# A change to a kernel

A Trainium2 kernel in Tile. Each change is traced through the code before it is run; then its result is given, and at the end why.

## The inputs

From the reference program:

~~~python
kernel_name = 'mk_seq_postln_d2_jaxref_r8_93d863'
~~~

The reference program's inputs, by name, type and shape:

~~~text
L0_attn_x: float32 [16, 512, 128]
L0_attn_Wq: float32 [128, 128]
L0_attn_Wk: float32 [128, 128]
L0_attn_Wv: float32 [256, 128]
L0_attn_Wg: float32 [256, 128]
L0_attn_Wo: float32 [128, 256]
L0_attn_g_norm_w: float32 [64]
L0_ffn_router_kernel_DE: float32 [128, 8]
L0_ffn_kernel_gating_EDF: float32 [8, 128, 256]
L0_ffn_kernel_up_EDF: float32 [8, 128, 256]
L0_ffn_kernel_down_EFD: float32 [8, 256, 128]
L1_attn_Wq: float32 [8, 16, 16]
L1_attn_Wk: float32 [8, 16, 16]
L1_attn_Wv: float32 [8, 16, 16]
L1_attn_W1: float32 [128, 128]
L1_attn_W2: float32 [128, 128]
L1_attn_gn_w: float32 [128]
L1_attn_gn_b: float32 [128]
L1_ffn_Wg: float32 [128, 8]
L1_ffn_W1: float32 [8, 128, 512]
L1_ffn_W3: float32 [8, 128, 512]
L1_ffn_W2: float32 [8, 512, 128]
~~~

## The kernel

This version passes the check below. Parts that the changes do not touch are left out, as marked.

~~~python
import math
from collections import deque
from contextlib import ExitStack, nullcontext
from functools import partial
import concourse.bass as bass
import concourse.tile as tile
from concourse import mybir
from concourse._compat import with_exitstack
F32 = mybir.dt.float32
I32 = mybir.dt.int32
U32 = mybir.dt.uint32
AF = mybir.ActivationFunctionType
ALU = mybir.AluOpType
AX = mybir.AxisListType
PSUM = bass.MemoryType.PSUM
P = 128
EPS = 1e-5
GUESS = float(0x5F3759DF)
E = 8
W = 3
YG = 3
STEPS = 26, 23
AHEAD = 3
PARTS = ((2, 4, 4), (6,)), ((3, 3, 4), (2, 2), (2,))
WAITS = "for indirect DMAs"
BK = 128
H0, DK0, DV0 = 4, 32, 64
H1, D1 = 8, 16
_COLS = {}
def _region(B, T):
    return BK + max(sum(parts) for layer in PARTS for parts in layer) * T
def _blocks(parts, T):
    n, blocks = 0, []
    for i, part in enumerate(parts):
        n += part * T * 2 // BK
        blocks.append(n + (E - 1 if i == len(parts) - 1 else 1 - E) - sum(blocks))
    assert min(blocks) > 0 and max(blocks) <= 64
    return blocks
def _layout(T):
    nc_ = T // P
    at = 0
# ... lines 42 to 69 left out
    def col(name):
        a, b = _COLS[name]
        return c[:, a:b]
# ... lines 73 to 78 left out
    half = DK0 // 2
# ... lines 80 to 128 left out
):
    nc = tc.nc
    B, T, D = x.shape
    C = T // P
# ... lines 133 to 135 left out
    RS = _region(B, T)
    assert all(sum(sum(parts) for parts in layer) == B for layer in PARTS)
    wp = ctx.enter_context(tc.tile_pool(name="wp", bufs=1))
    dp = ctx.enter_context(tc.tile_pool(name="dp", bufs=1, space=bass.MemoryType.DRAM))
    xp = ctx.enter_context(tc.tile_pool(name="xp", bufs=2))
    ap = ctx.enter_context(tc.tile_pool(name="ap", bufs=2))
    sp = ctx.enter_context(tc.tile_pool(name="sp", bufs=2))
    gp = ctx.enter_context(tc.tile_pool(name="gp", bufs=2))
    bp = ctx.enter_context(tc.tile_pool(name="bp", bufs=3))
    ps_g = ctx.enter_context(tc.tile_pool(name="ps_g", bufs=3, space=PSUM))
    ps_o = ctx.enter_context(tc.tile_pool(name="ps_o", bufs=1, space=PSUM))
    ps_a = ctx.enter_context(tc.tile_pool(name="ps_a", bufs=4, space=PSUM))
    def load_xT(b):
        t = xp.tile([P, T], F32, bufs=W + 1, tag="xT0", name=f"xT0_{b}")
        nc.sync.dma_start(out=t, in_=xT_in[b])
        return t
    cs = wp.tile([P, consts.shape[1]], F32, name="cs")
    nc.scalar.dma_start(out=cs, in_=consts)
    xTs = {b: load_xT(b) for b in range(W)}
    def const(name):
        a, b = _COLS[name]
        return cs[:, a:b]
    def loaded(name, src, shape):
        t = wp.tile(shape, F32, name=name)
        nc.sync.dma_start(out=t, in_=src)
        return t
# ... lines 162 to 167 left out
    w1_sb = loaded("w1_sb", w1, [P, D])
# ... lines 169 to 176 left out
    zeros = wp.tile([P, D], F32, name="zeros")
    nc.gpsimd.memset(zeros, 0.0)
    kept = {}
    for l in range(2):
        for b in range(B):
            kept[l, b] = dp.tile([P, C * D], F32, name=f"kept_{l}_{b}")
# ... lines 183 to 185 left out
    def depends(later, earlier, reason):
        tc.add_manual_dep(
            later.ins,
            earlier.ins.name,
            mybir.DependencyInfo(mybir.DependencyClass.Sync, mybir.DependencyReason.DATA),
            reason=reason,
        )
    def mark(instruction):
        marks.append(instruction)
    def move(now=False):
        if not moves or not (marks or now):
            return
        begun = moves.popleft()()
        if marks:
            depends(begun, marks[-1], "paced by the other engines")
            marks.clear()
    def psum_a(name):
        return ps_a.tile([P, 512], F32, tag="psa", name=name)
    def transposed(src, name, tag, bufs=2):
        pt = psum_a(f"pt_{name}")
        for c in range(C):
            nc.tensor.transpose(pt[:, bass.ts(c, P)], src[:, c, :], ident)
        t = xp.tile([P, T], F32, bufs=bufs, tag=tag, name=name)
        mark(nc.scalar.copy(t, pt))
        return t
    def inv_std(var, shape, scale, name):
        n = shape[1]
        for k in shape[2:]:
            n *= k
        hv = sp.tile([P, n], F32, tag=f"hv{n}", name=f"hv_{name}")
        nc.vector.tensor_scalar(hv, var, -0.5 * scale, -0.5 * EPS, ALU.mult, ALU.add)
        rs = sp.tile([P, n], F32, tag=f"rs{n}", name=f"rs_{name}")
        nc.vector.tensor_scalar(
            rs.bitcast(I32), hv.bitcast(I32), -0.5, GUESS - 2.0**30 - 2.0**22, ALU.mult, ALU.add
        )
        t = sp.tile([P, n], F32, tag=f"rt{n}", name=f"rt_{name}")
        for _ in range(3):
            nc.vector.tensor_tensor(t, rs, rs, ALU.mult)
            nc.vector.tensor_tensor(t, t, hv, ALU.mult)
            nc.vector.scalar_tensor_tensor(rs, t, 1.5, rs, ALU.add, ALU.mult)
        return rs
    def layernorm(r, name, tag, bufs=2):
        stats = sp.tile([P, C, nc.vector.BN_STATS_DIM], F32, tag="stats", name=f"st_{name}")
        mv = sp.tile([P, C, nc.vector.BN_AGGR_DIM], F32, tag="mv", name=f"mv_{name}")
        for c in range(C):
            nc.vector.bn_stats(stats[:, c, :], r[:, c, :])
        for c in range(C):
            nc.vector.bn_aggr(mv[:, c, :], stats[:, c, :])
        rs = inv_std(mv[:, :, 1], [P, C], 1.0, name)
        nb = sp.tile([P, C], F32, tag="nb", name=f"nb_{name}")
        nc.vector.scalar_tensor_tensor(nb, mv[:, :, 0], -1.0, rs, ALU.mult, ALU.mult)
        yield
        y = xp.tile([P, C, D], F32, tag=tag, name=name, bufs=bufs)
        for c in range(C):
            nc.scalar.activation(
                y[:, c, :], r[:, c, :], AF.Identity, bias=nb[:, c : c + 1], scale=rs[:, c : c + 1]
            )
        return y
    class Group:
        def __init__(self, l, g, begin):
# ... lines 246 to 250 left out
            self.rows = dp.tile([E * RS, D], F32, name=f"rin_{self.name}")
            self.results = dp.tile([sum(self.counts) * BK, D], F32, name=f"rout_{self.name}")
# ... lines 253 to 257 left out
            def own(shape, name, dtype=F32):
                return gp.tile(shape, dtype, bufs=1, tag=f"{name}{self.name}", name=f"{name}_{self.name}")
            self.own = own
            self.two, self.slot = own(shape, "two"), own(shape, "slot")
            self.w, self.place = own(shape, "gw"), own(shape, "place", I32)
            self.used = const("first")
            self.puts = []
            self.routed = 0
# ... lines 266 to 268 left out
    def route(b, xt, xT, router, softmax_first, group, name):
        S = [P, C, E]
        k = b - group.begin
        mm = sp.tile([P, 2, C, E], F32, tag="mm", name=f"mm_{name}")
        pl = psum_a(f"pl_{name}")
        for c in range(C):
            nc.tensor.matmul(
                pl[:, c * E : (c + 1) * E], xT[:, bass.ts(c, P)], router, start=True, stop=True
            )
        lg = sp.tile(S, F32, tag="lg", name=f"lg_{name}")
        nc.vector.tensor_copy(lg, pl[:, : C * E].rearrange("p (c e) -> p c e", e=E))
        yield
        top = sp.tile(S, F32, tag="top8", name=f"top_{name}")
        whose = sp.tile(S, U32, tag="whose", name=f"whose_{name}")
# ... lines 283 to 289 left out
        nc.vector.tensor_tensor(
            mm.rearrange("p k c e -> p (k c) e"),
            const("number")[:, None, :].to_broadcast([P, 2 * C, E]),
            two.rearrange("p k c -> p (k c)")[:, :, None].to_broadcast([P, 2 * C, E]),
            ALU.is_equal,
        )
        ms = sp.tile(S, F32, tag="ms", name=f"ms_{name}")
        nc.vector.tensor_tensor(ms, mm[:, 0], mm[:, 1], ALU.add)
        pc = psum_a(f"pc_{name}")
        nc.tensor.matmul(pc[:, : C * E], causal, ms, start=True, stop=True)
        nc.tensor.matmul(
            pc[:, C * E : 2 * C * E],
            const("ones"),
            ms.rearrange("p c e -> p e c"),
            start=True,
            stop=True,
        )
        yield
        run = sp.tile([P, E, C + 1], F32, tag="run", name=f"run_{name}")
# ... lines 309 to 312 left out
        upto = sp.tile([P, E, C + 1], F32, tag="upto", name=f"upto_{name}")
        nc.vector.tensor_tensor_scan(
            upto.rearrange("p e c -> p (e c)"),
            const("reset"),
            run.rearrange("p e c -> p (e c)"),
            0.0,
# ... lines 319 to 322 left out
        group.routed += 1
        group.since[k] = len(group.runs)
        row = sp.tile(S, F32, tag="row", name=f"row_{name}")
        nc.vector.tensor_tensor(
# ... lines 327 to 331 left out
        pick = sp.tile([P, 2, C, E], F32, tag="pick", name=f"pick_{name}")
        nc.vector.tensor_tensor(
            pick.rearrange("p k c e -> p k (c e)"),
            mm.rearrange("p k c e -> p k (c e)"),
            row.rearrange("p c e -> p (c e)")[:, None, :].to_broadcast([P, 2, C * E]),
            ALU.mult,
        )
        nc.vector.tensor_reduce(group.slot[:, k], pick, AX.X, ALU.add)
        at = sp.tile([P, 2 * C], I32, bufs=4, tag="at", name=f"at_{name}")
        nc.vector.tensor_copy(at, group.slot[:, k].rearrange("p k c -> p (k c)"))
        def put(n):
            moved = nc.gpsimd.indirect_dma_start(
                out=group.rows,
                out_offset=bass.IndirectOffsetOnAxis(ap=at[:, n : n + 1], axis=0),
                in_=xt[:, n % C, :],
                in_offset=None,
# ... lines 348 to 353 left out
            return moved
        moves.extend(partial(put, n) for n in range(2 * C))
        yield
        dif = sp.tile([P, C], F32, tag="dif", name=f"dif_{name}")
        if softmax_first:
            z = sp.tile(S, F32, tag="z", name=f"z_{name}")
            nc.vector.tensor_tensor(z, top, top[:, :, 0:1].to_broadcast(S), ALU.subtract)
            th = sp.tile(S, F32, tag="th", name=f"th_{name}")
            nc.scalar.activation(th, z, AF.Tanh, scale=0.5)
            yield
            den = sp.tile(S, F32, tag="den", name=f"den_{name}")
            nc.vector.tensor_scalar(den, th, -1.0, 1.0, ALU.mult, ALU.add)
            rec = sp.tile(S, F32, tag="rec", name=f"rec_{name}")
            nc.vector.reciprocal(rec, den)
            ex = sp.tile(S, F32, tag="ex", name=f"ex_{name}")
            nc.vector.scalar_tensor_tensor(ex, th, 1.0, rec, ALU.add, ALU.mult)
            total = sp.tile([P, C], F32, tag="total", name=f"total_{name}")
            nc.vector.tensor_reduce(total, ex, AX.X, ALU.add)
            rtot = sp.tile([P, C], F32, tag="rtot", name=f"rtot_{name}")
# ... lines 373 to 376 left out
        td = sp.tile([P, C], F32, tag="td", name=f"td_{name}")
        nc.scalar.activation(td, dif, AF.Tanh, scale=0.5)
        yield
        nc.vector.tensor_scalar(group.w[:, k, 0], td, -0.5, 0.5, ALU.mult, ALU.add)
        nc.vector.tensor_scalar(group.w[:, k, 1], td, 0.5, 0.5, ALU.mult, ALU.add)
    def sort(group):
        part = len(group.runs)
        last = part == len(group.parts) - 1
        blocks = group.counts[part]
        n = f"{group.name}_{part}"
        first, blk = const("first"), const("blk")
        done = group.runs[-1][1] if part else None
        def small(name):
            return sp.tile([P, E], F32, tag=name, name=f"{name}_{n}")
        count = small("count")
        nc.vector.tensor_tensor(count, group.used, first, ALU.subtract)
        most = group.size * T // BK
        some = [P, E, most]
        if last:
            reach = count
# ... lines 397 to 399 left out
        gt = sp.tile(some, F32, bufs=1, tag="pos", name=f"gtn_{n}")
        nc.vector.tensor_tensor(
            gt,
            reach[:, :, None].to_broadcast(some),
            blk[:, None, :most].to_broadcast(some),
            ALU.is_gt,
        )
# ... lines 407 to 412 left out
        end = small("end")
        nc.vector.tensor_tensor_scan(end, const("ones")[:, :E], size, 0.0, ALU.mult, ALU.add)
        begin = small("begin")
        nc.vector.tensor_tensor(begin, end, size, ALU.subtract)
        at = const("blkp")
        mine = small("mine")
        nc.vector.tensor_scalar(mine, begin, at, None, ALU.is_le)
# ... lines 420 to 429 left out
        bt = sp.tile([P, 2], F32, tag="bt", name=f"bt_{n}")
        nc.vector.tensor_reduce(bt[:, 0:1], start, AX.X, ALU.add)
        nc.vector.tensor_tensor(mine, mine, const("e128"), ALU.mult)
        nc.vector.tensor_reduce(bt[:, 1:2], mine, AX.X, ALU.add)
        pb = psum_a(f"pb_{n}")[:1, : 2 * P].rearrange("o (k p) -> o k p", p=P)
        for k in range(2):
            nc.tensor.matmul(pb[:, k], bt[:, k : k + 1], ident, start=True, stop=True)
        table = gp.tile([1, 2, 64], I32, tag="blocks", name=f"blocks_{n}")
        nc.vector.tensor_copy(table, pb[:, :, :64])
        here = BK * sum(group.counts[:part])
        away = group.own([P, E], f"away{part}")
        nc.vector.scalar_tensor_tensor(away, begin, float(here - 1), first, ALU.add, ALU.subtract)
        if part:
            nc.vector.tensor_tensor(away, away, done, ALU.subtract)
        now = None
        if not last:
            now = group.own([P, E], f"done{part}")
            nc.vector.tensor_scalar(now, begin, -1.0, float(BK * blocks), ALU.mult, ALU.add)
# ... lines 448 to 450 left out
        else:
            all_ = size
            if part:
                all_ = small("all")
                nc.vector.tensor_tensor(all_, size, done, ALU.add)
            from_ = group.own([P, E], "from")
            nc.vector.scalar_tensor_tensor(from_, all_, float(1 - BK), first, ALU.add, ALU.add)
            late = group.own([P, E], "late")
# ... lines 459 to 462 left out
    def places(group):
        first = const("first")
        steps = []
        for i in range(1, len(group.runs)):
            n = f"{group.name}_{i}"
            at = group.own([P, E], f"at{i}")
# ... lines 469 to 474 left out
        while k < group.size:
            m = 1
            while m < 4 and k + m < group.size and group.since[k + m] == group.since[k]:
                m += 1
            n, some, R = f"{group.name}_{k}", slice(k, k + m), m * 2 * C
            each = [P, R, E]
            def wide(v):
                return v[:, None, :].to_broadcast(each)
            def flat(v):
                return v[:, some].rearrange("p b k c -> p (b k c)")
            def deep(v):
                return v[:, :, None].to_broadcast(each)
            slot = flat(group.slot)
            pos = sp.tile(each, F32, bufs=1, tag="pos", name=f"pos_{n}")
            add = sp.tile(each, F32, bufs=1, tag="addp", name=f"addp_{n}")
# ... lines 490 to 497 left out
            nc.vector.tensor_tensor(
                add, wide(const("number")), deep(flat(group.two)), ALU.is_equal
            )
            nc.vector.tensor_tensor(pos, pos, add, ALU.mult)
            sum_ = sp.tile([P, R], F32, tag="addr", name=f"addr_{n}")
# ... lines 503 to 506 left out
    def scores(banks, kT, qT):
        n = len(banks[0])
        for i in range(n):
            for r in range(4):
                nc.tensor.matmul(banks[r][i], kT(r, i), qT(r, i), start=True, stop=True)
    def masked(sc, r, bank):
        return nc.vector.tensor_tensor(
            sc[:, r],
            bank.rearrange("p (c t) -> p c t", t=P),
            causal[:, None, :].to_broadcast([P, C, P]),
            ALU.mult,
        )
    def spill(l, b, t):
        nc.scalar.dma_start(out=kept[l, b], in_=t.rearrange("p c d -> p (c d)"))
    wvc = wp.tile([P, D], F32, name="wvc")
    pwv = psum_a("pwv")[:, :D]
    nc.tensor.matmul(pwv, w_v1T_sb, const("cent"), start=True, stop=True)
    nc.vector.tensor_copy(wvc, pwv)
    vs = []
    for k in range(2):
        v = wp.tile([P, C, H1 // 2, 3, D1], F32, name=f"vs_{k}")
        nc.gpsimd.memset(v.rearrange("p c g s e -> p (c g) s e")[:, :, 1], 0.0)
        vs.append(v)
    def attention0(b, xT, group):
        n = f"a0_{b}"
        v = ap.tile([P, C, HV0], F32, tag="v", name=f"v_{n}")
        sg = ap.tile([P, C, HV0], F32, tag="g", name=f"sg_{n}")
        qk = ap.tile([P, C, 2 * P], F32, tag="qk", name=f"qk_{n}")
        qkT = ap.tile([P, 2, T], F32, tag="qkT", name=f"qkT_{n}")
        half = DK0 // 2
        shape = [P, 2 * H0, 2, half]
        for c in range(C):
            lhsT = xT[:, bass.ts(c, P)]
            pa = psum_a(f"pa_{n}_{c}")
            nc.tensor.matmul(pa[:, : 2 * P], lhsT, w_in0_sb[:, : 2 * P], start=True, stop=True)
            pb = psum_a(f"pb_{n}_{c}")
            nc.tensor.matmul(pb, lhsT, w_in0_sb[:, 2 * P :], start=True, stop=True)
            src = pa[:, : 2 * P].rearrange("p (g s i) -> p g s i", s=2, i=half)
            qa = ap.tile(shape, F32, bufs=1, tag="qa", name=f"qa_{n}_{c}")
            qb = ap.tile(shape, F32, bufs=1, tag="qb", name=f"qb_{n}_{c}")
            nc.vector.tensor_tensor(qa, src, cos[:, c, :, None, :].to_broadcast(shape), ALU.mult)
            nc.vector.tensor_tensor(
                qb, src[:, :, ::-1, :], sin[:, c].rearrange("p g (s i) -> p g s i", s=2), ALU.mult
            )
            nc.scalar.copy(v[:, c], pb[:, :HV0])
            mark(nc.scalar.activation(sg[:, c], pb[:, HV0:], AF.Silu))
            nc.vector.tensor_tensor(
                qk[:, c],
                qa.rearrange("p g s i -> p (g s i)"),
                qb.rearrange("p g s i -> p (g s i)"),
# ... lines 557 to 559 left out
            if c % 2:
                pq = psum_a(f"pq_{n}_{c}").rearrange("p (a c t) -> p a c t", a=2, t=P)
                for i in range(2):
                    for j in range(2):
                        nc.tensor.transpose(pq[:, j, i], qk[:, c - 1 + i, bass.ts(j, P)], ident)
                nc.scalar.copy(qkT[:, :, (c - 1) * P : (c + 1) * P], pq.rearrange("p a c t -> p a (c t)"))
                yield
        pk = psum_a(f"pk_{n}")[:, : (C - 1) * DV0].rearrange("p (c e) -> p c e", e=DV0)
        for c in range(C - 1):
            for h in range(H0):
                rows = slice(h * DK0, (h + 1) * DK0)
                nc.tensor.matmul(
                    pk[rows, c:],
                    qk[:, c, P + h * DK0 : P + (h + 1) * DK0],
                    v[:, c, None, h * DV0 : (h + 1) * DV0].to_broadcast([P, C - 1 - c, DV0]),
                    start=c == 0,
                    stop=c == C - 2,
                )
        st = ap.tile([P, C - 1, H0, DV0], F32, tag="st", name=f"st_{n}")
        nc.vector.tensor_tensor(
            st,
            pk[:, :, None, :].to_broadcast([P, C - 1, H0, DV0]),
            const("hm0")[:, None, :, None].to_broadcast([P, C - 1, H0, DV0]),
            ALU.mult,
        )
        yield
        banks = [psum_a(f"psc_{n}_{h}") for h in range(H0)]
        scores(
            [[k[:, bass.ts(c, P)] for c in range(C)] for k in banks],
            lambda h, c: qkT[h * DK0 : (h + 1) * DK0, 1, bass.ts(c, P)],
            lambda h, c: qkT[h * DK0 : (h + 1) * DK0, 0, bass.ts(c, P)],
        )
        sc = ap.tile([P, H0, C, P], F32, tag="sc", name=f"sc_{n}")
        for h in range(H0):
            mark(masked(sc, h, banks[h]))
        yield
        og = ap.tile([P, C, HV0], F32, tag="og", name=f"og_{n}")
        sq = ap.tile([P, C, HV0], F32, tag="qk", name=f"sq_{n}")
        ss = sp.tile([P, C * H0], F32, tag="ss", name=f"ss_{n}")
        for c in range(C):
            po = psum_a(f"po_{n}_{c}")
            if c:
                nc.tensor.matmul(
                    po[:, :HV0],
                    qkT[:, 0, bass.ts(c, P)],
                    st[:, c - 1].rearrange("p h e -> p (h e)"),
                    start=True,
                    stop=False,
                )
            for h in range(H0):
                nc.tensor.matmul(
                    po[:, h * DV0 : (h + 1) * DV0],
                    sc[:, h, c],
                    v[:, c, h * DV0 : (h + 1) * DV0],
                    start=c == 0,
                    stop=c == 0 or h == H0 - 1,
                )
            nc.scalar.activation(sq[:, c], po[:, :HV0], AF.Square)
            mark(nc.vector.tensor_tensor(og[:, c, :], po[:, :HV0], sg[:, c], ALU.mult))
            yield
        if b + W < B:
            xTs[b + W] = load_xT(b + W)
        nc.vector.tensor_reduce(ss, sq.rearrange("p c (h e) -> p (c h) e", e=DV0), AX.X, ALU.add)
        rs = inv_std(ss, [P, C * H0], 1.0 / DV0, n)
        heads = og.rearrange("p c (h e) -> p (c h) e", e=DV0)
        nc.vector.tensor_tensor(
            heads, heads, rs[:, :, None].to_broadcast([P, C * H0, DV0]), ALU.mult
        )
        yield
        onT = ap.tile([P, 2, T], F32, tag="qkT", name=f"onT_{n}")
        for j in range(2):
            pt = psum_a(f"pon_{n}_{j}")
            for c in range(C):
                nc.tensor.transpose(pt[:, bass.ts(c, P)], og[:, c, bass.ts(j, P)], ident)
            mark(nc.scalar.copy(onT[:, j], pt))
            yield
        py = psum_a(f"py_{n}")
        for c in range(C):
            at = bass.ts(c, P)
            nc.tensor.matmul(py[:, at], xT[:, at], ident, start=True, stop=False)
            for j in range(2):
                nc.tensor.matmul(py[:, at], onT[:, j, at], w_o0_sb[:, j, :], start=False, stop=j == 1)
        r = ap.tile([P, C, D], F32, bufs=1, tag="r", name=f"r_{n}")
        mark(nc.scalar.copy(r.rearrange("p c d -> p (c d)"), py))
        yield
        x1 = yield from layernorm(r, f"x1_{b}", "xr", 4)
        spill(0, b, x1)
        yield
        x1T = transposed(x1, f"x1T_{b}", "xlT")
        yield
        yield from route(b, x1, x1T, router0_sb, True, group, f"f0_{b}")
    def attention1(b, xt, group):
        n = f"a1_{b}"
        xT = transposed(xt, f"xT_{n}", "xT1")
        yield
        qkT = ap.tile([P, 2, T], F32, tag="qkT", name=f"qkT_{n}")
        for j, decay in enumerate(("dq1", "dk1")):
            pa = psum_a(f"pa_{n}_{j}")
            nc.tensor.matmul(pa, w_in1_sb[:, bass.ts(j, P)], xT, start=True, stop=True)
            nc.vector.tensor_tensor(qkT[:, j], pa, const(decay), ALU.mult)
        v = vs[b % 2]
        pv = psum_a(f"pv_{n}")
        for c in range(C):
            nc.tensor.matmul(pv[:, bass.ts(c, P)], xT[:, bass.ts(c, P)], wvc, start=True, stop=True)
        nc.scalar.copy(
            v.rearrange("p c g s e -> p (c g) s e")[:, :, ::2],
            pv.rearrange("p (g s e) -> p g s e", s=2, e=D1),
        )
        yield
        pg = psum_a(f"pg_{n}")
        nc.tensor.matmul(pg, w1_sb, xT, start=True, stop=True)
        kg = ap.tile([P, 2, T], F32, tag="v", name=f"kg_{n}")
        k, sg = kg[:, 0], kg[:, 1]
        nc.scalar.activation(sg, pg, AF.Silu)
        pt = psum_a(f"ptk_{n}")
        for c in range(C - 1):
            nc.tensor.transpose(pt[:, bass.ts(c, P)], qkT[:, 1, bass.ts(c, P)], ident)
        nc.scalar.copy(k[:, : (C - 1) * P], pt[:, : (C - 1) * P])
        kk = ap.tile([P, 2, T], F32, tag="g", name=f"kk_{n}")
        for j, which in enumerate(("even", "odd")):
            nc.scalar.activation(kk[:, j], qkT[:, 1], AF.Copy, scale=const(which))
        yield
        o = ap.tile([P, 2, T], F32, tag="og", name=f"o_{n}")
        oT, sq = o[:, 0], o[:, 1]
        for half in range(2):
            banks = [psum_a(f"psc_{n}_{half}_{r}") for r in range(4)]
            scores(
                [[k_[:, bass.ts(i, P)] for i in range(4)] for k_ in banks],
                lambda r, i: kk[r * 32 : (r + 1) * 32, i // 2, bass.ts(half * 2 + i % 2, P)],
                lambda r, i: qkT[r * 32 : (r + 1) * 32, 0, bass.ts(half * 2 + i % 2, P)],
            )
            sc = ap.tile([P, 4, C, P], F32, tag="sc", name=f"sc_{n}_{half}")
            for r in range(4):
                mark(masked(sc, r, banks[r]))
            yield
            if not half:
                pk = psum_a(f"pk_{n}")[:, : (C - 1) * P].rearrange("p (c e) -> p c e", e=P)
                for c in range(C - 1):
                    for i in range(c + 1):
                        nc.tensor.matmul(
                            pk[:, c].rearrange("p (g s e) -> p g s e", s=2, e=D1),
                            k[:, bass.ts(i, P)],
                            v[:, i, :, ::2],
                            start=i == 0,
                            stop=i == c,
                        )
                st = ap.tile([P, C - 1, P], F32, tag="st", name=f"st_{n}")
                nc.vector.tensor_tensor(
                    st, pk, const("sm1")[:, None, :].to_broadcast([P, C - 1, P]), ALU.mult
                )
                yield
            po = psum_a(f"po_{n}_{half}")
            for i in range(2):
                c = half * 2 + i
                if c:
                    nc.tensor.matmul(
                        po[:, bass.ts(i, P)], st[:, c - 1], qkT[:, 0, bass.ts(c, P)], start=True, stop=False
                    )
                for j in range(2):
                    for r in range(4):
                        pair = v[:, c, r].rearrange("p s e -> p (s e)")
                        nc.tensor.matmul(
                            po[r * 32 : (r + 1) * 32, bass.ts(i, P)],
                            pair[:, j * D1 : j * D1 + 32],
                            sc[:, r, j * 2 + i],
                            start=c == 0 and j == 0,
                            stop=j == 1,
                        )
            at = slice(half * 2 * P, (half + 1) * 2 * P)
            nc.scalar.copy(oT[:, at], po[:, : 2 * P])
            mark(nc.scalar.activation(sq[:, at], po[:, : 2 * P], AF.Square))
            yield
        pw = psum_a(f"pw_{n}")[:, : C * H1]
        for c in range(C):
            nc.tensor.matmul(
                pw[:, c * H1 : (c + 1) * H1], sq[:, bass.ts(c, P)], const("hm1"), start=True, stop=True
            )
        rs = inv_std(pw, [P, C * H1], 1.0 / D1, n)
        wide = [P, C * H1, D1]
        nc.scalar.copy(sq.rearrange("p (g e) -> p g e", e=D1), rs[:, :, None].to_broadcast(wide))
        yield
        pr = psum_a(f"pr_{n}")
        for c in range(C):
            nc.tensor.matmul(
                pr[:, bass.ts(c, P)],
                sq[:, bass.ts(c, P)],
                ident,
                start=True,
                stop=True,
            )
        nc.vector.scalar_tensor_tensor(oT, oT, gnw1_sb, pr, ALU.mult, ALU.mult)
        nc.vector.scalar_tensor_tensor(oT, oT, gnb1_sb, sg, ALU.add, ALU.add)
        yield
        py = psum_a(f"py_{n}")
        for c in range(C):
            nc.tensor.matmul(
                py[:, bass.ts(c, P)], oT[:, bass.ts(c, P)], w2_sb, start=True, stop=True
            )
        r = ap.tile([P, C, D], F32, bufs=1, tag="r", name=f"r_{n}")
        mark(nc.vector.tensor_tensor(r, py.rearrange("p (c d) -> p c d", d=D), xt, ALU.add))
        yield
        x3 = yield from layernorm(r, f"x3_{b}", "xr", 4)
        spill(1, b, x3)
        yield
        x3T = transposed(x3, f"x3T_{b}", "xlT")
        yield
        yield from route(b, x3, x3T, router1_sb, False, group, f"f1_{b}")
    def experts(group, part, table, blocks, puts):
        ex, nf = ((ex0, NF0), (ex1, NF1))[group.layer]
        F = nf * P
        base = sum(group.counts[:part])
        def place(at, most):
            return nc.values_load(
                at,
                engines=[mybir.EngineType.SP],
                min_val=0,
                max_val=most,
                skip_runtime_bounds_check_because="sums of counts that are bounded by the shapes",
            )
        def load(i):
            n = f"{group.name}_{part}_{i}"
            with tc.issue_after(loads[-2].ins) if len(loads) > 1 else nullcontext():
                row = place(table[:1, 0, i : i + 1], E * RS - BK)
                wrow = place(table[:1, 1, i : i + 1], (E - 1) * P)
            xb = bp.tile([P, D], F32, bufs=4, tag="xb", name=f"xb_{n}")
# ... lines 785 to 787 left out
            tc.declare_no_dep(
                begun.ins, group=f"rows_{group.name}", keep=[p.ins for p in puts], reason="later rows"
            )
            tc.add_to_no_dep_group(f"reads_{group.name}", begun.ins)
            w = bp.tile([P, 2 * F], F32, bufs=4, tag="w", name=f"w_{n}")
            nc.sync.dma_start(out=w, in_=ex[bass.ds(wrow, P), : 2 * F])
            wd = bp.tile([P, F], F32, bufs=6, tag="wd", name=f"wd_{n}")
            loads.append(nc.sync.dma_start(out=wd, in_=ex[bass.ds(wrow, P), 2 * F :]))
            return xb, w, wd
        def turn(some):
            n = f"{group.name}_{part}_{some[0]}"
            m = len(some)
            if jobs or any(slots):
                pt = ps_o.tile([P, m, BK], F32, tag="pso", name=f"pt_{n}")
            else:
                pt = psum_a(f"pt_{n}")[:, : m * BK].rearrange("p (k r) -> p k r", r=BK)
            for k, i in enumerate(some):
                nc.tensor.transpose(pt[:, k], loaded_[i][0], ident)
            xbT = bp.tile([P, m, BK], F32, bufs=2, tag="xbT", name=f"xbT_{n}")
            nc.scalar.copy(xbT, pt)
            for k, i in enumerate(some):
                turned[i] = xbT[:, k]
        def up(some):
            n = f"{group.name}_{part}_{some[0]}"
            shape = [P, len(some) * nf, BK]
            h = bp.tile(shape, F32, bufs=4, tag="h", name=f"h_{n}")
            sg = bp.tile(shape, F32, bufs=2, tag="sg", name=f"sg_{n}")
            banks = []
            for k in range(2):
                bank = ps_g.tile(shape, F32, tag="psg", name=f"pgu_{n}_{k}")
                for m, i in enumerate(some):
                    for f in range(nf):
                        nc.tensor.matmul(
                            bank[:, m * nf + f],
                            loaded_[i][1][:, k * F + f * P : k * F + (f + 1) * P],
                            turned[i],
                            start=True,
                            stop=True,
                        )
                banks.append(bank)
            mark(nc.scalar.activation(sg, banks[0], AF.Silu))
            nc.vector.tensor_tensor(h, sg, banks[1], ALU.mult)
            for m, i in enumerate(some):
                done[i] = h[:, m * nf : (m + 1) * nf]
        def down(some):
            n = f"{group.name}_{part}_{some[0]}"
            py = ps_o.tile([P, len(some), D], F32, tag="pso", name=f"py_{n}")
            for m, i in enumerate(some):
                wd, h = loaded_.pop(i)[2], done.pop(i)
                for f in range(nf):
                    nc.tensor.matmul(
                        py[:, m], h[:, f], wd[:, f * P : (f + 1) * P], start=f == 0, stop=f == nf - 1
                    )
            yb = bp.tile([P, len(some), D], F32, bufs=3, tag="yb", name=f"yb_{n}")
            mark(nc.scalar.copy(yb, py))
            at = group.results[(base + some[0]) * BK : (base + some[-1] + 1) * BK]
            nc.scalar.dma_start(out=at.rearrange("(k p) d -> p k d", p=BK), in_=yb)
        loaded_, turned, done = {}, {}, {}
        fill = 4 // nf
        pairs = [tuple(range(i, min(i + 2, blocks))) for i in range(0, blocks, 2)]
        for k in range(-2, len(pairs) + 1):
            if k + 2 < len(pairs):
                for i in pairs[k + 2]:
                    loaded_[i] = load(i)
            if 0 <= k + 1 < len(pairs):
                turn(pairs[k + 1])
            if 0 <= k < len(pairs):
                for m in range(0, len(pairs[k]), fill):
                    up(pairs[k][m : m + fill])
                    yield
# ... lines 858 to 860 left out
    def gather(l, b):
# ... lines 862 to 864 left out
        y = ap.tile([P, 2, C, D], F32, bufs=YG, tag="yg", name=f"yg_{l}_{b}")
        rows = y.rearrange("p k c d -> p (k c) d")
        here = [0]
        def get(n):
            here[0] += 1
            return nc.gpsimd.indirect_dma_start(
                out=rows[:, n],
                out_offset=None,
                in_=group.results,
                in_offset=bass.IndirectOffsetOnAxis(ap=place[:, n : n + 1], axis=0),
            )
        moves.extend(partial(get, n) for n in range(2 * C))
        xt = xp.tile([P, C, D], F32, bufs=YG + 1, tag="xk", name=f"xk_{l}_{b}")
        nc.sync.dma_start(out=xt.rearrange("p c d -> p (c d)"), in_=kept[l, b])
        return y, xt, here
    def combined(l, b, tag):
        group, name = groups[l, b], f"c{l}_{b}"
        k = b - group.begin
        while gathered[l, b][2][0] < 2 * C:
            yield WAITS
        y, xt, _ = gathered.pop((l, b))
        flat = y.rearrange("p k c d -> p (k c) d")
        w = group.w[:, k].rearrange("p k c -> p (k c)")
        tc.keep_in_program_order(
            nc.vector.tensor_tensor(
                flat, flat, w[:, :, None].to_broadcast([P, 2 * C, D]), ALU.mult
            )
        )
# ... lines 893 to 895 left out
        yield
        return (yield from layernorm(r, f"y_{name}", tag, 4))
    groups = {}
    part_of = {}
    for l in range(2):
        b = 0
        for g, parts in enumerate(PARTS[l]):
            begin = b
            for i, part in enumerate(parts):
                for _ in range(part):
                    part_of[l, b] = (l, g, i), begin
# ... lines 907 to 909 left out
    def fetch():
        for l, most in ((0, 2), (1, 1 if jobs else YG)):
            b = fetched[l]
            held = sum(1 for k, _ in gathered if k == l)
            if b < B and groups.get((l, b)) in ready and held < most:
                gathered[l, b] = gather(l, b)
                fetched[l] += 1
    def attention(l, b):
        group = groups[l, b]
        if l == 0:
            yield from attention0(b, xTs.pop(b), group)
        else:
            while (0, b) not in gathered:
                yield WAITS
            x2 = yield from combined(0, b, "x2")
            yield
            yield from attention1(b, x2, group)
    def final(group):
        for b in range(group.begin, group.begin + group.size):
            while (1, b) not in gathered:
                yield
            y = yield from combined(1, b, "x2")
            yield
            nc.scalar.dma_start(out=out[b].rearrange("(c p) d -> p c d", p=P), in_=y)
            yield
    jobs = [(l, b) for l in range(2) for b in range(B)]
    left = {}
    for part, _ in part_of.values():
        left[part] = left.get(part, 0) + 1
    queue, finals = [], []
    ready = set()
    fetched = [0, 0]
    def work(group, part, table, blocks, need):
        while len(group.puts) < need:
            yield
        last = part == len(group.parts) - 1
        others = places(group) if last else iter(())
        for _ in experts(group, part, table, blocks, group.puts[:need]):
# ... lines 948 to 951 left out
        if last:
            ready.add(group)
            if group.layer == 1:
                finals.append((0, final(group)))
    def step(some):
        if some and next(some[0][1], some) is some:
            some.pop(0)
    slots = [None] * W
    steps = 0
    owed, rate = 0.0, 0.0
    todo = 0
    while jobs or any(slots) or queue or finals:
        moved = held = False
        for k in range(W):
            if slots[k] is None and jobs and steps >= k * STEPS[0] / W:
                l, b = jobs[0]
                if l == 0 or groups[0, b] in ready:
                    jobs.pop(0)
                    if (l, b) not in groups:
                        (_, g, _), begin = part_of[l, b]
                        group = Group(l, g, begin)
# ... lines 973 to 975 left out
                else:
                    held = True
            if slots[k] is None:
                continue
            moved = True
            steps += 1
            move()
            (l, b), gen = slots[k]
            got = next(gen, slots)
            if got is WAITS:
                move(now=True)
            if got is slots:
                slots[k] = None
                part, _ = part_of[l, b]
                left[part] -= 1
                if not left[part]:
                    group = groups[l, b]
                    i, table, blocks, need = sort(group)
# ... lines 994 to 996 left out
            owed += rate
            while queue and owed >= 1.0:
                owed -= 1.0
                todo -= 1
                step(queue)
            if not queue:
                owed, todo = 0.0, 0
        if held:
            step(queue)
            todo -= 1
        if not moved:
            for _ in range(2):
                step(queue)
                move(now=True)
        fetch()
        step(finals)
_OUT = "out_dram"
def kernel(**inputs):
    import numpy as np
    import concourse.bacc as bacc
    from concourse.bass_utils import run_bass_kernel_spmd
    a = {k: np.asarray(v) for k, v in inputs.items()}
    def c(v):
        return np.ascontiguousarray(v)
    def blocks(w):
        full = np.zeros((H1 * D1, H1 * D1), w.dtype)
        for h in range(H1):
            full[h * D1 : (h + 1) * D1, h * D1 : (h + 1) * D1] = w[h]
        return full
    def experts(gating, up, down):
        n, f, d = down.shape
        down = down.reshape(n, f // P, P, d).transpose(0, 2, 1, 3).reshape(n, P, f // P * d)
        return np.concatenate([gating, up, down], axis=2).reshape(n * P, -1)
    x = a["L0_attn_x"]
    B, T, D = x.shape
    arrays = {
        "x": c(x),
        "xT": c(x.transpose(0, 2, 1)),
        "w_in0": c(
            np.concatenate(
# ... lines 1037 to 1065 left out
    args = [
        nc.dram_tensor(k, v.shape, mybir.dt.from_np(v.dtype), kind="ExternalInput").ap()
        for k, v in arrays.items()
    ]
    args.append(nc.dram_tensor(_OUT, (B, T, D), F32, kind="ExternalOutput").ap())
# ... lines 1071 to 1075 left out
~~~

## The check

Each version is built for the chip and then run in the instruction-level simulator with its race detector on. The run must end, and the outputs must be finite and agree with the reference within bounds. A version can fail by a data race, a semaphore race, a deadlock, NaN or inf, wrong values, a read of memory that it has not written, or a refusal by the build. The simulator fills memory that was never written with NaN and refuses most reads of bytes that still belong to an earlier tile. Tile gives a tile its slot at its first write; tiles of one tag take their slots in the order in which the code first writes them, while other ready work may be reordered; a deadlock over slots is found when the kernel is built. The race detector takes semaphore waits and drains, with what follows from them, as order. Queue order serves between TensorE's matmuls and transposes, except in the row-tile case below; on another engine it does not order a compute instruction's write after an earlier compute instruction's read, whatever the distance. It also counts as data races, when nothing orders them, two engines on one PSUM bank and 32-partition quadrant, reads included; two matmuls from different row tiles of one tiling mode into one bank and quadrant; and two Pool instructions in which different Q7 cores both read or both write the same 16 partitions, the cores being counted from each operand's start partition. A wait on an engine's compute instruction covers its earlier compute instructions. Most reads of SBUF or PSUM bytes last written under another tensor's name are refused, padding included.

## Change 1, to the kernel above

~~~diff
--- before.py
+++ after.py
@@ -652,11 +652,17 @@
         n = f"a1_{b}"
         xT = transposed(xt, f"xT_{n}", "xT1")
         yield
-        qkT = ap.tile([P, 2, T], F32, tag="qkT", name=f"qkT_{n}")
+        kg = ap.tile([P, 2, T], F32, tag="v", name=f"kg_{n}")
+        k, sg = kg[:, 0], kg[:, 1]
+        pg = psum_a(f"pg_{n}")
+        nc.tensor.matmul(pg, w1_sb, xT, start=True, stop=True)
+        nc.scalar.activation(sg, pg, AF.Silu)
+        qkT = ap.tile([P, 2, T], F32, tag="g", name=f"qkT_{n}")
         for j, decay in enumerate(("dq1", "dk1")):
             pa = psum_a(f"pa_{n}_{j}")
             nc.tensor.matmul(pa, w_in1_sb[:, bass.ts(j, P)], xT, start=True, stop=True)
             nc.vector.tensor_tensor(qkT[:, j], pa, const(decay), ALU.mult)
+        yield
         v = vs[b % 2]
         pv = psum_a(f"pv_{n}")
         for c in range(C):
@@ -665,19 +671,29 @@
             v.rearrange("p c g s e -> p (c g) s e")[:, :, ::2],
             pv.rearrange("p (g s e) -> p g s e", s=2, e=D1),
         )
-        yield
-        pg = psum_a(f"pg_{n}")
-        nc.tensor.matmul(pg, w1_sb, xT, start=True, stop=True)
-        kg = ap.tile([P, 2, T], F32, tag="v", name=f"kg_{n}")
-        k, sg = kg[:, 0], kg[:, 1]
-        nc.scalar.activation(sg, pg, AF.Silu)
+        kk = ap.tile([P, 2, T], F32, tag="qkT", name=f"kk_{n}")
+        for j, which in enumerate(("even", "odd")):
+            nc.scalar.activation(kk[:, j], qkT[:, 1], AF.Copy, scale=const(which))
+        yield
         pt = psum_a(f"ptk_{n}")
         for c in range(C - 1):
             nc.tensor.transpose(pt[:, bass.ts(c, P)], qkT[:, 1, bass.ts(c, P)], ident)
         nc.scalar.copy(k[:, : (C - 1) * P], pt[:, : (C - 1) * P])
-        kk = ap.tile([P, 2, T], F32, tag="g", name=f"kk_{n}")
-        for j, which in enumerate(("even", "odd")):
-            nc.scalar.activation(kk[:, j], qkT[:, 1], AF.Copy, scale=const(which))
+        yield
+        pk = psum_a(f"pk_{n}")[:, : (C - 1) * P].rearrange("p (c e) -> p c e", e=P)
+        for c in range(C - 1):
+            for i in range(c + 1):
+                nc.tensor.matmul(
+                    pk[:, c].rearrange("p (g s e) -> p g s e", s=2, e=D1),
+                    k[:, bass.ts(i, P)],
+                    v[:, i, :, ::2],
+                    start=i == 0,
+                    stop=i == c,
+                )
+        st = ap.tile([P, C - 1, P], F32, tag="st", name=f"st_{n}")
+        nc.vector.tensor_tensor(
+            st, pk, const("sm1")[:, None, :].to_broadcast([P, C - 1, P]), ALU.mult
+        )
         yield
         o = ap.tile([P, 2, T], F32, tag="og", name=f"o_{n}")
         oT, sq = o[:, 0], o[:, 1]
@@ -692,22 +708,6 @@
             for r in range(4):
                 mark(masked(sc, r, banks[r]))
             yield
-            if not half:
-                pk = psum_a(f"pk_{n}")[:, : (C - 1) * P].rearrange("p (c e) -> p c e", e=P)
-                for c in range(C - 1):
-                    for i in range(c + 1):
-                        nc.tensor.matmul(
-                            pk[:, c].rearrange("p (g s e) -> p g s e", s=2, e=D1),
-                            k[:, bass.ts(i, P)],
-                            v[:, i, :, ::2],
-                            start=i == 0,
-                            stop=i == c,
-                        )
-                st = ap.tile([P, C - 1, P], F32, tag="st", name=f"st_{n}")
-                nc.vector.tensor_tensor(
-                    st, pk, const("sm1")[:, None, :].to_broadcast([P, C - 1, P]), ALU.mult
-                )
-                yield
             po = psum_a(f"po_{n}_{half}")
             for i in range(2):
                 c = half * 2 + i
@@ -932,7 +932,10 @@
             yield
             nc.scalar.dma_start(out=out[b].rearrange("(c p) d -> p c d", p=P), in_=y)
             yield
-    jobs = [(l, b) for l in range(2) for b in range(B)]
+    jobs = [(0, b) for b in range(sum(PARTS[0][0]) + W)]
+    later = [(0, b) for b in range(len(jobs), B)], [(1, b) for b in range(B)]
+    while any(later):
+        jobs.extend(some.pop(0) for some in later[::-1] if some)
     left = {}
     for part, _ in part_of.values():
         left[part] = left.get(part, 0) + 1
~~~

### Trace

1. The diff in order.
 - Hunk 1, `attention1`: `kg` (tag "v") and the gate matmul `pg` move to the front. `qkT` goes from tag "qkT" to "g". A yield follows it.
 - Hunk 2: `kk` goes from tag "g" to "qkT" and is written before `ptk`. `pk` and `st` move ahead of the scores, both behind one yield.
 - Hunk 3: the old `if not half` block is removed.
 - Hunk 4: `jobs` becomes 13 layer-0 jobs, then layer-1 and layer-0 jobs in turn, then the rest of layer 1.

2. Sizes. With `C` = 4 and T = 512, `kg`, `qkT` and `kk` are [P, 2, 512], 4096 bytes per partition. In `attention0`, `v` and `sg` are [P, 4, 256], also 4096 bytes, and so is its `qkT`. Every tag keeps its maximum, so SBUF does not grow. PSUM is 3 + 1 + 4 = 8 banks, as before.

3. Does anything read before its writer?
 - `sg` is written by `nc.scalar.activation(sg, pg, AF.Silu)` and read in the final `scalar_tensor_tensor`.
 - `kk[:, j]` reads `qkT[:, 1]`, written by the j = 1 decay multiply one segment earlier.
 - `ptk` transposes the same bytes. `k[:, :384]` is written before `pk` reads `k[:, bass.ts(i, P)]` for i = 0..2, so column 383 is the last.
 - `v[:, i, :, ::2]` is written by the copy from `pv` two segments before `pk`. The middle slice comes from the memset.
 - `st` is used in `po` for c = 1, 2, 3 as `st[:, c - 1]`, after its write.
 
 All names have writers on this path.

4. Accumulation in `pk`. Column block c = 0 runs i = 0; c = 1 runs i = 0, 1; c = 2 runs i = 0, 1, 2. Each group opens with `start` after the previous one has ended. The Trainium skill's PSUM page says a first matmul clears the has-written bits of the bank and not its data, so finished blocks stay intact. The operands are unchanged.

5. The removed block sat between half 0's masks and its `po`. Among the waits that go with it are VectorE after the `pk` matmuls, and `po` after `st`. Both come from tracked tile accesses and move with the code. At half 0, `po` still waits for `masked` through `sc` and for `st`.

6. Do the moved matmuls share a bank with 32-row tiles? `pk`, `ptk` and `pg` use the whole array and their own `psa` tile. The four score banks are separate tiles, one per r. A `psa` slot changes hands only after its VectorE or ScalarE reader, so a completed read separates the old matmul from the new one. No unordered pair appears.

7. Legality. `kk` is a ScalarE Copy from SBUF with a per-partition scale, as before. The score operands start at partitions 0, 32, 64 and 96 on both sides. `qkT` and `kk` have the same shape as before, so no operand form is new.

8. Job list. `sum(PARTS[0][0])` is 10, plus `W` = 3 gives (0,0)..(0,12). `later[::-1]` puts layer 1 first: (1,0), (0,13), (1,1), (0,14), (1,2), (0,15), (1,3), (1,4), ..., (1,15). That is 13 + 6 + 13 = 32 jobs, each once, with order kept inside each layer.

9. Can a held head block its own condition? (1,0) needs `groups[0, 0] in ready`, whose batches are 0..9, all listed earlier. While held, `step(queue)` runs each round, and with no slot moving the queue is stepped twice with `move(now=True)`. (1,10) needs the group of 10..15, and (0,15) stands before (1,3). The queue is first in, first out: layer 1's first part, from (1,2), may stand ahead of that group's work, but it needs only puts already queued. The host loop therefore ends. The middle of `work` is left out.

10. Gathers. For layer 0 at most 2 are held, for layer 1 at most 1 while `jobs` is nonempty; that makes 3, and tag "yg" has 3 slots. `xT0` has 4: `load_xT(b + W)` runs late in job b, and the last one, 15, is issued in job 12. Jobs 13..15 issue none.

11. Slot order across the two kinds of job. `attention0` first writes v, g, qk, qkT, st, sc, og and later `onT` in qkT. New `attention1` writes v, g, qkT, st, sc, og. The old one took qkT before v and g, and st after sc. Jobs of both layers, now adjacent more often, take their shared tags in one order, which removes opposite-order waits.

12. Could three tiles of tag "v" be live with 2 slots? That would be fatal: `silu` into the third `kg` would hold `pg`'s bank while the first job's later `psa` tiles stand behind it. In `attention1` segments, with 3 in `combined` and 1 for `xT`, `kg` lives from about 5 to 14. In `attention0`, `v` lives from 1 to 12. Starts come at `steps` 0, 9 and 18, so gaps are about 9, 5 and 9. Two jobs apart is at least 14 rounds. All layer 1: windows 5..14, 14..23, 19..28, 28..37; two are live at most. Mixed: (1,0) 5..14, (0,13) 10..21, (1,1) 19..28. Fine.

13. Same question after a hold. If (1,0) is held until several slots are empty, (1,0), (0,13) and (1,1) could start together. (0,13) then has `v` in 1..12. (1,0) waits for 8 gather moves, and (1,1) for 8 more, so its `kg` comes around 10, late in that window. The alternation helps here. A hold at (1,10) would be worse: three layer-1 jobs would start in one round, separated only by their gathers. Whether it occurs depends on `rate`, whose computation is left out.

14. `vs[b % 2]`. Job b writes it in segment 6 and reads it last in segment 12. Job b + 2 writes it in its own segment 6. In code order that overwrite must come more than 6 rounds later. All-layer-1 spacing gives at least 14. In the mixed stretch (1,0) and (1,2) are four jobs apart. Only the bunching of step 13 could threaten it.

15. Paced moves. Each move begun while `marks` is nonempty waits on `marks[-1]`. A layer-1 job queues 8 gathers and 8 puts and has about 7 marked segments, plus the experts' marks. Mixing in layer-0 jobs, with 13 marked segments and only 8 puts, eases that ratio. The `at` and "xr" tiles, 4 each, are under no more pressure than in the all-layer-1 stretch.

16. Weighing. Data flow, sizes, banks and job coverage close. The riskiest new access is the earlier `kg` write in tag "v" beside layer-0 jobs; it closes by the matching tag order and by the start rule `steps >= k * STEPS[0] / W`. What remains is a slot deadlock after a hold, and less likely an overwritten `vs`, both resting on unseen rates. The forecast is that the version passes.

Verdict before the run: it passes the check (chance of passing: 66 in 100).

### Result

The version deadlocked.

~~~text
DeadlockException: Deadlock detected!
Tile xk_0_7_9139 (needed by I-9140, InstDMACopy from kernel.py::878) is waiting for a slot of tag 'xk' of pool 'xp' (bufs=4); all of that tag's slots are held by xk_0_3_6690, xk_0_4_7448, xk_0_5_8357, xk_0_6_8418.
Tile v_a0_15_7569 (needed by I-7581, InstTensorCopy from kernel.py::551) is waiting for a slot of tag 'v' of pool 'ap' (bufs=2); all of that tag's slots are held by kg_a1_2_7543, v_a0_14_7379.
Tile qkT_a0_15_7572 (needed by I-7661, InstTensorCopy from kernel.py::565) is waiting for a slot of tag 'qkT' of pool 'ap' (bufs=2); all of that tag's slots are held by kk_a1_2_7593, qkT_a0_14_7382.
Tile psc_a1_2_0_0_7697 (needed by I-7701, InstMatmult from kernel.py::511) is waiting for a slot of tag 'psa' of pool 'ps_a' (bufs=4); all of that tag's slots are held by pb_a0_15_0_7575, pb_a0_15_1_7626, pb_a0_15_2_7684, pq_a0_15_1_7656.
If the tiles on a line above must be live at the same time, raise bufs= for their tag or give some of them another tag.
  line 1074, in kernel: with tile.TileContext(nc) as tc:
~~~

## Trying a fix

Step 12 named the fatal shape, but its spacing was wrong. `v_a0_14`, `kg_a1_2` and `v_a0_15` want the two slots of "v"; `qkT_a0_14`, `kk_a1_2` and `qkT_a0_15` want those of "qkT". `v_a0_15`'s copy must drain `pb_a0_15_0`, which holds a "psa" bank with `pb_a0_15_1`, `pb_a0_15_2` and `pq_a0_15_1`. `psc_a1_2_0_0` gets none, so `kk_a1_2` cannot end; `kg_a1_2` ends later still. `v_a0_14` is likely stuck behind the same banks. The "xk" line is later code. The new `jobs` order mixes lengths, while `steps >= k * STEPS[0] / W` spaces only the first starts; a hold likely bunched these. Code order must admit at most two jobs between `v` or `xT` and `r`. Admission there covers every shared `ap` tag without more SBUF, whatever the unseen `rate`.

~~~diff
--- before.py
+++ after.py
@@ -528,6 +528,10 @@
         nc.gpsimd.memset(v.rearrange("p c g s e -> p (c g) s e")[:, :, 1], 0.0)
         vs.append(v)
+    entered = set()
     def attention0(b, xT, group):
         n = f"a0_{b}"
+        while len(entered) == 2:
+            yield
+        entered.add(n)
         v = ap.tile([P, C, HV0], F32, tag="v", name=f"v_{n}")
         sg = ap.tile([P, C, HV0], F32, tag="g", name=f"sg_{n}")
@@ -642,4 +646,5 @@
         r = ap.tile([P, C, D], F32, bufs=1, tag="r", name=f"r_{n}")
         mark(nc.scalar.copy(r.rearrange("p c d -> p (c d)"), py))
+        entered.remove(n)
         yield
         x1 = yield from layernorm(r, f"x1_{b}", "xr", 4)
@@ -651,4 +656,7 @@
     def attention1(b, xt, group):
         n = f"a1_{b}"
+        while len(entered) == 2:
+            yield
+        entered.add(n)
         xT = transposed(xt, f"xT_{n}", "xT1")
         yield
@@ -758,4 +766,5 @@
         r = ap.tile([P, C, D], F32, bufs=1, tag="r", name=f"r_{n}")
         mark(nc.vector.tensor_tensor(r, py.rearrange("p (c d) -> p c d", d=D), xt, ALU.add))
+        entered.remove(n)
         yield
         x3 = yield from layernorm(r, f"x3_{b}", "xr", 4)
~~~

A third job writes its first `v`, `xT` or `kg` in the code only after an earlier job's last use of them, so two slots suffice. An admitted job meets no `WAITS` before it leaves, so the host loop ends. Layer-1 jobs, admitted or waiting, hold `x2`: three of them and one final fill its four slots. Remaining risks are the single `r` slot, unchanged, and paced moves or `rate` shifted by the extra rounds. No tile or bank is added, so passing is likelier than not. Chance of passing: 74 in 100.

The patched version passed the check.

The run confirms that admitting two jobs removes the deadlock; the patched version was not run on a chip. It cures the fault for the check, but with more order than needed: a third job waits until `r` even after `v` is free. "Admission there covers every shared `ap` tag" is false: `r`, with `bufs=1`, is read after `entered.remove(n)`. That a hold bunched the starts was a guess at left-out lines.

## Why change 1 failed

The rule comes from the message and the stated slot rule: a tag's tiles take their slots in code order, so a third tile waits until one of the two older ones has ended. If the code that ends them stands after it, the wait is harmless only while the third tile's job does not hold the PSUM banks which that code needs; here it held all four. Before the change, the list had every layer-0 job before the first layer-1 job, and that list likely kept the windows apart; no run shown measures them.

On a chip. The build stops while the instructions are being ordered, so no program exists and nothing reaches a chip.

The trace in hindsight. Step 12 named the mechanism, a third tile of "v" with banks behind it, then closed it with "gaps are about 9, 5 and 9". The start rule sets only the first three starts, that is, the first two gaps. No printed line resets `steps`, so the rule stays true afterwards, and a freed slot is refilled in the next round unless the head job is held. The mixed list was followed for only (1,0), (0,13) and (1,1).

Step 13 claimed "The alternation helps here". In the triple that failed it did not: a layer-1 job may idle in `WAITS` and reaches `kg` at least four yields in, while the layer-0 job behind it writes `v` in its first segment. Nothing printed in the failing version counts open windows. The exact rounds depend on waits.

Step 16 credited the same start rule. Step 11 listed `onT` but still claimed "one order", although `onT` takes tag "qkT" a second time, after "og"; and equal order does not help when banks are taken before the third slot. The overwritten `vs` that steps 14 and 16 left as a risk has no guard of its own in the patched version, and the message does not report it.

To carry over. When a change mixes two kinds of interleaved jobs, count the live tiles per shared tag after the start-up phase as well, and check whether the start rule still spaces jobs then. If three can open a tag with two slots, see whether the third already holds the PSUM banks that the other two need.
